# A change to a kernel

A Trainium2 kernel in raw Bass. Each change is traced through the code before it is run; then its result is given, and at the end why.

## The inputs

From the reference program:

~~~python
kernel_name = 'mk_conv_attn_hybrid_d2_conv_nchw384_r4_ec6125'
~~~

The reference program's inputs, by name, type and shape:

~~~text
x: float32 [16, 96, 16, 16]
L0_conv_weight_coord: float32 [1, 4, 2]
L0_conv_radius: float32 [1, 4, 1, 1]
L0_conv_weights: float32 [1, 96, 4]
L1_attn_w_attn: float32 [96, 288]
L1_attn_w_proj: float32 [96, 96]
L1_ffn_W1: float32 [384, 96]
L1_ffn_b1: float32 [384]
L1_ffn_W2: float32 [96, 384]
L1_ffn_b2: float32 [96]
~~~

## The kernel

This version passes the check below. Parts that the changes do not touch are left out, as marked.

~~~python
from contextlib import ExitStack
import numpy as np
import concourse.bass as bass
from concourse import mybir
F32 = mybir.dt.float32
BF16 = mybir.dt.bfloat16
ALU = mybir.AluOpType
ACT = mybir.ActivationFunctionType
AX = mybir.AxisListType
ds = bass.ds
P = 128
B, C, SIDE = 16, 96, 16
T = SIDE * SIDE
NT = T // P
HEADS = 6
HD = C // HEADS
KSIZE = 11
POINTS = 4
PAIRS = B // 2
HID = 4 * C
HC = HID // P
QGROUPS = 5
GB = B // QGROUPS
GT = GB * T
FIRST = 2 * T
SPANS = [slice(0, FIRST), slice(FIRST, GT)]
TILES = [range(0, FIRST // P), range(FIRST // P, GT // P)]
GN_GROUP = 3
W1_ROWS = HID // QGROUPS
W2_ROWS = C // QGROUPS
GN_EPS, LN_EPS, Q_EPS, QB = 1e-5, 1e-5, 1e-5, 128.0
NEG = -1e30
SLOTS = [(0, 0), (0, 1), (0, 2), (1, 0), (1, 1), (2, 0)]
KROWS = len(SLOTS) * HD
GN_COLS = [slice(0, 2), slice(2, 4), slice(4, 8), slice(8, B)]
X_LOADS = [slice(0, 2), slice(2, 4), slice(4, 8), slice(8, 12), slice(12, B)]
LN2_COLS = [slice(g * GB * NT, (g + 1) * GB * NT) for g in range(QGROUPS)]
RING = 6
FIRST_ORDER = [(5, 4, 6), (4, 5, 6, 2, 3), (1, 2, 3, 5, 6)]
def shape_constants():
    lin = np.linspace(-1.0, 1.0, KSIZE).astype(np.float32)
    pad = KSIZE // 2
    row = np.arange(P)
    ix, o = row % SIDE, np.arange(SIDE)
    dx = ix[:, None] - o[None] + pad
    gx = np.where((dx >= 0) & (dx < KSIZE), lin[np.clip(dx, 0, KSIZE - 1)], np.float32(1e30))
    gy = []
    for half in range(NT):
        iy = half * (P // SIDE) + row // SIDE
        dy = iy[:, None] - o[None] + pad
        gy.append(np.where((dy >= 0) & (dy < KSIZE), lin[np.clip(KSIZE - 1 - dy, 0, KSIZE - 1)], np.float32(1e30)))
    inv = (1.0 / np.float32(10000.0) ** (np.arange(0, HD, 2, dtype=np.float32) / np.float32(HD))).astype(np.float32)
    ang = np.repeat(np.arange(T, dtype=np.float32)[:, None] * inv[None], 2, axis=1)
    sign = np.where(np.arange(HD) % 2 == 0, -1.0, 1.0).astype(np.float32)
    lay = lambda t: np.tile(t.reshape(NT, P, 1, HD), (1, 1, 2 * HEADS, 1)).transpose(1, 0, 2, 3).reshape(P, -1)
    parts = [gx, gy[0], gy[1], lay(np.cos(ang)), lay(np.sin(ang) * sign)]
    return np.ascontiguousarray(np.concatenate([a.astype(np.float32) for a in parts], axis=1))
N_GRID = SIDE + NT * SIDE
N_ROPE = NT * 2 * C
O_COS, O_SIN = N_GRID, N_GRID + N_ROPE
N_CONST = N_GRID + 2 * N_ROPE
def build(nc, x, x_tok, cone_row, conv_w, w_attn, w_proj, w1, b1, w2, b2, const, out):
    x_v = x.rearrange("b c h w -> c b (h w)")
    out_v = out.rearrange("b c h w -> c b (h w)")
    with ExitStack() as ctx:
        def sb(name, shape, dt=F32):
            return ctx.enter_context(nc.sbuf_tensor(name, shape, dt))
        def sem(name):
            return ctx.enter_context(nc.semaphore(name))
        xn_ring = sb("xn_ring", [C, 2, 2, T])
        tok = sb("tok", [P, B, NT, C])
        xs_ring = sb("xs_ring", [P, 2, POINTS, NT, 2, C])
        toep = sb("toep", [P, POINTS, NT, SIDE, SIDE])
        cst = sb("cst", [P, N_CONST])
        cone_bc = sb("cone_bc", [P, POINTS * 3])
        same = sb("same", [C, C])
        cw_bc = sb("cw_bc", [P, POINTS, C])
        grid_t = sb("grid_t", [P, POINTS, N_GRID])
# ... lines 79 to 88 left out
        gn_mv = sb("gn_mv", [C, B, 2])
        gn_tmp = sb("gn_tmp", [C, 3, B])
        gn_mean = sb("gn_mean", [C, B])
# ... lines 92 to 125 left out
        w1_b = sb("w1_b", [C + 1, HID])
        w2_b = sb("w2_b", [P, HC, C])
        w_sum = sb("w_sum", [P, 2, QGROUPS])
        w_mean = sb("w_mean", [P, 2, QGROUPS])
        b2_s = sb("b2_s", [C, 1])
# ... lines 131 to 150 left out
        bank = ctx.enter_context(nc.psum_tensor("bank", [P, 8, 512], F32))
        s_xall = [sem(f"s_xall{i}") for i in range(len(X_LOADS))]
        s_cone_row = sem("s_cone_row")
        s_offsets = sem("s_offsets")
        s_xs0 = sem("s_xs0")
        s_weights = sem("s_weights")
        s_xtok = [sem(f"s_xtok{i}") for i in range(4)]
# ... lines 158 to 165 left out
        s_cw = sem("s_cw")
# ... lines 167 to 172 left out
        s_gsq = sem("s_gsq")
# ... lines 174 to 178 left out
        s_toep = sem("s_toep")
# ... lines 180 to 182 left out
        s_gnsteps = sem("s_gnsteps")
# ... lines 184 to 191 left out
        s_xnt = sem("s_xnt")
        s_xs = sem("s_xs")
        s_cv = sem("s_cv")
# ... lines 195 to 269 left out
        def gn_sums(k, moment):
            first = GN_COLS[k].start + B * moment
            n = GN_COLS[k].stop - GN_COLS[k].start
            return bank[0:C, 4, first:first + n]
        def load_x_all(eng, k):
            eng.dma_start(x_all[:, X_LOADS[k], :], x_v[:, X_LOADS[k], :]).then_inc(s_xall[k], 16)
        def x2_bank(g, part):
            return {(0, 0): 0, (0, 1): 1, (1, 0): 2, (1, 1): 1}.get((g, part), 7)
        def wait(eng, semaphore, count):
            if isinstance(count, int) and count <= 0:
                return
            eng.wait_ge(semaphore, count)
        def run(step, start, last):
            for n in range(start, last):
                step(0, n)
        @block.sync
        def _(sp):
            load_x_all(sp, 0)
            sp.dma_start(cw_bc[:].rearrange("p k c -> p (k c)"), conv_w.broadcast_to([P, POINTS * C])).then_inc(s_cw, 16)
            sp.dma_start(wa[:], w_attn).then_inc(s_wa, 16)
            def load_tokens(k):
                sp.dma_start(tok[:, 4 * k:4 * k + 4, :, :], x_tok[:, 4 * k:4 * k + 4, :, :]).then_inc(s_xtok[k], 16)
            load_x_all(sp, 3)
            load_tokens(0)
            sp.wait_ge(s_ones16, 1)
            sp.dma_start(stack[KROWS:KROWS + 1, :, :, 1, :].rearrange("o r h n -> o (r h) n"), ones16[:]
                         ).then_inc(s_kones, 16)
            sp.dma_start(cst[:, O_COS:N_CONST], const[:, O_COS:N_CONST]).then_inc(s_ropet, 16)
            for k in range(1, 4):
                load_tokens(k)
            sp.dma_start(wp[:], w_proj).then_inc(s_weights, 16)
            sp.wait_ge(s_xn, PAIRS)
            def stack_image(b):
                slot = b % RING
                sp.wait_ge(s_p0, b + 1)
                sp.wait_ge(s_p1, b + 1)
                sp.wait_ge(s_p2, b + 1)
                wait(sp, s_sk, HEADS * (b - RING + 1))
                for r, (kp, qp) in enumerate(SLOTS):
                    q_part = parts[0:C, ds((b * 6 + qp) * T, T)]
                    src = bass.AP(q_part.tensor, q_part.offset, [q_part.ap[0], [(3 + kp - qp) * T, 2], [1, T]])
                    dst = stack[r * HD:(r + 1) * HD, slot, :, :, :].rearrange("d h s n -> d (h s n)")
                    sp.dma_start(dst, src).then_inc(s_stack[slot], 16)
            def max_row(b):
                slot = b % RING
                sp.wait_ge(s_mtc, b + 1)
                for t in range(NT):
                    sp.dma_start(stack[KROWS:KROWS + 1, slot, :, 0, t * P:(t + 1) * P],
                                 nmax_t[t * HEADS:(t + 1) * HEADS, b % 2, :]).then_inc(s_mrow[slot], 16)
            for b in range(RING):
                stack_image(b)
            max_row(0)
            max_row(1)
            for b in range(2, B):
                max_row(b)
                if b + RING - 2 < B:
                    stack_image(b + RING - 2)
            def store(g, batches, cols):
                n = batches.stop - batches.start
                sp.dma_start(out_v[:, batches, :], out_ring[:, g % 2, cols].rearrange("c (b n) -> c b n", b=n)
                             ).then_inc(s_store[g % 2], 16)
            for g in range(QGROUPS - 1):
                if g == QGROUPS - 2:
                    sp.wait_ge(s_last, 1)
                    sp.dma_start(out_v[:, B - 1, :], last_out).then_inc(s_last_store, 16)
                sp.wait_ge(s_out, 2 * (g + 1))
                store(g, slice(g * GB, (g + 1) * GB), slice(0, GT))
            g = QGROUPS - 1
            sp.wait_ge(s_out, 2 * g + 1)
            store(g, slice(g * GB, g * GB + FIRST // T), SPANS[0])
            sp.wait_ge(s_out, 2 * g + 2)
            store(g, slice(g * GB + FIRST // T, (g + 1) * GB), SPANS[1])
            sp.wait_ge(s_store[0], 16 * 4)
            sp.wait_ge(s_store[1], 16 * 2)
            sp.wait_ge(s_last_store, 16)
        @block.gpsimd
        def _(pool):
# ... lines 347 to 361 left out
            nc.gpsimd.affine_select(out=mask[:], in_=mask[:], compare_op=ALU.is_ge, fill=NEG, base=0,
                                    pattern=[[-1, P]], channel_multiplier=1)
            nc.gpsimd.memset(ones16[:], 1.0).then_inc(s_ones16, 1)
            nc.gpsimd.memset(clip_at[:, 0:1], QB - Q_EPS)
            nc.gpsimd.memset(clip_at[:, 1:2], -(QB - Q_EPS))
            nc.gpsimd.memset(ones[:], 1.0).then_inc(s_setup, 1)
            def gn_rstds(k):
                cols = GN_COLS[k]
                pool.wait_ge(s_gvar, k + 1)
                nc.gpsimd.tensor_tensor(gn_rstd[:, cols], gn_tmp[:, 2, cols], mhalf[0:C, cols],
                                        ALU.pow).then_inc(s_grstd, 1)
            pool.wait_ge(s_cone_row, 16)
            pool.wait_ge(s_offsets, 16)
            at = cone_bc[:, 0:2 * POINTS].rearrange("p (q k) -> p q k", k=2)
            for k, cols in enumerate((slice(0, SIDE), slice(SIDE, N_GRID))):
                n = cols.stop - cols.start
                last = nc.gpsimd.tensor_tensor(
                    grid_t[:, :, cols], cst[:, cols].unsqueeze(1).broadcast_to([P, POINTS, n]),
                    at[:, :, k].unsqueeze(2).broadcast_to([P, POINTS, n]), ALU.subtract)
            last.then_inc(s_grid, 1)
            pool.wait_ge(s_grid, 1)
            nc.gpsimd.tensor_scalar(grid_n[:], grid_t[:], -1.0, None, ALU.mult).then_inc(s_grid, 1)
            gn_rstds(0)
            nc.gpsimd.memset(v_ring[:], 1.0).then_inc(s_vones, 1)
            gn_rstds(1)
            gn_rstds(2)
            def sines(i, n0, u):
                b = 2 * (n0 + 2 * i) + u
                wait(pool, s_qk, b + 1)
                wait(pool, s_rope, b - 1)
                swapped = qk_ring[:, u, :].rearrange("p (n t) -> p n t", t=2)[:, :, ::-1]
                nc.gpsimd.tensor_tensor(rs_ring[:, u, :].rearrange("p (n t) -> p n t", t=2), swapped,
                                        cst[:, O_SIN:O_SIN + N_ROPE].rearrange("p (n t) -> p n t", t=2),
                                        ALU.mult).then_inc(s_rsin, 1)
            def third(i, n0, u):
                b = 2 * (n0 + 2 * i) + u
                wait(pool, s_p1, b + 1)
                nc.gpsimd.tensor_tensor(parts_v[:, ds(2 * b, 2), 2, :], rest_ring[:, u], parts_v[:, ds(2 * b, 2), 1, :],
                                        ALU.subtract).then_inc(s_p2, 1)
            def ln_rstds(i, n0):
                wait(pool, s_lnvar, n0 + 2 * i + 1)
                nc.gpsimd.tensor_tensor(ln_rstd[:, n0 % 2, :], ln_var[:, n0 % 2, :], mhalf[:, 0:4],
                                        ALU.pow).then_inc(s_lnrstd, 1)
# ... lines 405 to 470 left out
            def limit_part(g):
                pool.wait_ge(s_sc2, g + 1)
                y = y2_ring[:, g % 2, SPANS[1]]
                lo, hi = lim2[0:C, g % 2, 2:3], lim2[0:C, g % 2, 1:2]
                nc.gpsimd.tensor_scalar(y, y, hi, lo, ALU.min, ALU.max).then_inc(s_clip2b, 1)
            second_rstd(3)
            second_norm(3)
# ... lines 478 to 482 left out
                limit_part(g)
        @block.scalar
        def _(act):
            act.dma_start(cone_bc[:], cone_row.broadcast_to([P, POINTS * 3])).then_inc(s_cone_row, 16)
            act.dma_start(cst[:, 0:N_GRID], const[:, 0:N_GRID]).then_inc(s_offsets, 16)
            load_x_all(act, 1)
            load_x_all(act, 2)
            load_x_all(act, 4)
            act.dma_start(w1_b[0:C, :], w1).then_inc(s_weights, 16)
            act.dma_start(w2_b[:], w2).then_inc(s_weights, 16)
            act.dma_start(w1_b[C:C + 1, :], b1.rearrange("(o c) -> o c", o=1)).then_inc(s_weights, 16)
            act.dma_start(b2_s[:], b2.rearrange("(c o) -> c o", o=1), allow_slow_non_contiguous=True).then_inc(s_weights, 16)
            def normalise(i, n0):
                j, s = n0 + 2 * i, n0 % 2
                wait(act, s_xnt, j - 1)
                for u in range(2):
                    b = 2 * j + u
                    last = nc.scalar.activation(xn_ring[:, s, u, :],
                                                x_all[:, ds(b, 1), :].rearrange("c o n -> c (o n)"), ACT.Identity,
                                                bias=gn_shift[:, ds(b, 1)], scale=gn_rstd[:, ds(b, 1)])
                last.then_inc(s_xn, 1)
            def cone_relu(p):
                act.wait_ge(s_cone, p + 1)
                m = toep[:, p].rearrange("p t y x -> p (t y x)")
                nc.scalar.activation(m, m, ACT.Relu).then_inc(s_toep, 1)
            def qkv_out(i, n0, u):
                b = 2 * (n0 + 2 * i) + u
# ... lines 510 to 520 left out
            def second_cast(i, n0, u):
                b = 2 * (n0 + 2 * i) + u
                wait(act, s_rest, b + 1)
                nc.scalar.copy(parts_v[:, ds(2 * b, 2), 1, :], rest_ring[:, u]).then_inc(s_p1, 1)
# ... lines 525 to 561 left out
            normalise(0, 0)
            cone_relu(0)
            cone_relu(1)
            act.wait_ge(s_gshift, 2)
            normalise(0, 1)
            cone_relu(2)
            cone_relu(3)
            act.wait_ge(s_wac, 1)
            nc.scalar.copy(wa[:], bank[0:C, 6, 0:3 * C]).then_inc(s_wacopy, 1)
            act.wait_ge(s_gshift, 3)
# ... lines 572 to 589 left out
            def values(b):
                nc.scalar.copy(v_ring[:, b % 2, :, :, 0:HD].rearrange("p t h d -> p (t h) d"),
                               v_all[:, b, :, :].rearrange("p t (h d) -> p (t h) d", d=HD)).then_inc(s_v, 1)
            def sums_out(b):
                act.wait_ge(s_pv, b + 1)
                wait(act, s_otr, b - 1)
                nc.scalar.copy(o_ring[:, b % 2, :], bank[0:C, 7, :]).then_inc(s_o, 1)
# ... lines 597 to 688 left out
        def _(dve):
# ... lines 690 to 695 left out
            def gn_stats(batches):
                for b in batches:
                    for k in range(len(X_LOADS)):
                        if b == X_LOADS[k].start:
                            dve.wait_ge(s_xall[k], 16)
                    nc.vector.bn_stats(gn_st[:, b, :], x_all[:, b, :]).then_inc(s_gst, 1)
            def gn_channels(k):
                cols = GN_COLS[k]
                for b in range(cols.start, cols.stop):
                    dve.wait_ge(s_gst, b + 1)
                    last = nc.vector.bn_aggr(gn_mv[:, b, :], gn_st[:, b, :])
                last.then_inc(s_gmv, 1)
            def gn_means(k):
                cols = GN_COLS[k]
                dve.wait_ge(s_gps, 2 * k + 1)
                nc.vector.tensor_scalar(gn_mean[:, cols], gn_sums(k, 0), 1.0 / GN_GROUP, None,
                                        ALU.mult).then_inc(s_gnsteps, 1)
                dve.wait_ge(s_gnsteps, 3 * k + 1)
                nc.vector.tensor_tensor(gn_tmp[:, 0, cols], gn_mv[:, cols, 0], gn_mean[:, cols],
                                        ALU.subtract).then_inc(s_gnsteps, 1)
                dve.wait_ge(s_gnsteps, 3 * k + 2)
                nc.vector.tensor_tensor(gn_tmp[:, 1, cols], gn_tmp[:, 0, cols], gn_tmp[:, 0, cols],
                                        ALU.mult).then_inc(s_gnsteps, 1)
                dve.wait_ge(s_gnsteps, 3 * k + 3)
                nc.vector.tensor_tensor(gn_tmp[:, 0, cols], gn_tmp[:, 1, cols], gn_mv[:, cols, 1],
                                        ALU.add).then_inc(s_gsq, 1)
            def gn_vars(k):
                cols = GN_COLS[k]
                dve.wait_ge(s_gps, 2 * k + 2)
                nc.vector.tensor_scalar(gn_tmp[:, 2, cols], gn_sums(k, 1), 1.0 / GN_GROUP,
                                        GN_EPS, ALU.mult, ALU.add).then_inc(s_gvar, 1)
            def cone(p):
                gx = grid_t[:, p, 0:SIDE].unsqueeze(1).broadcast_to([P, NT * SIDE, SIDE])
                gy = grid_t[:, p, SIDE:N_GRID].unsqueeze(2).broadcast_to([P, NT * SIDE, SIDE])
                nc.vector.tensor_tensor(toep[:, p].rearrange("p t y x -> p (t y) x"), gx, gy,
                                        ALU.add).then_inc(s_cone, 1)
            def gn_shifts(k):
                cols = GN_COLS[k]
                dve.wait_ge(s_grstd, k + 1)
                nc.vector.scalar_tensor_tensor(gn_shift[:, cols], gn_mean[:, cols], -1.0, gn_rstd[:, cols],
                                               ALU.mult, ALU.mult).then_inc(s_gshift, 1)
            def weigh(i, n0):
                j, s = n0 + 2 * i, n0 % 2
                dve.wait_ge(s_xnt, j + 1)
                wait(dve, s_cv, j - 1)
                src = bank[:, s, 0:NT * 2 * C].rearrange("p (k c) -> p k c", c=C)
                for p in range(POINTS):
                    w = cw_bc[:, p, :].unsqueeze(1).broadcast_to([P, NT * 2, C])
                    last = nc.vector.tensor_tensor(xs_ring[:, s, p].rearrange("p t b c -> p (t b) c"), src, w, ALU.mult)
                last.then_inc(s_xs, 1)
            def weigh_first(p):
                src = bank[:, 0, 0:NT * 2 * C].rearrange("p (k c) -> p k c", c=C)
                w = cw_bc[:, p, :].unsqueeze(1).broadcast_to([P, NT * 2, C])
                nc.vector.tensor_tensor(xs_ring[:, 0, p].rearrange("p t b c -> p (t b) c"), src, w,
                                        ALU.mult).then_inc(s_xs0 if p < POINTS - 1 else s_xs, 1)
            dve.wait_ge(s_cone_row, 16)
            nc.vector.reciprocal(nrinv[:, 0, :], cone_bc[:, 2 * POINTS:3 * POINTS]).then_inc(s_rinv, 1)
            dve.wait_ge(s_rinv, 1)
            nc.vector.tensor_scalar(nrinv[:, 1, :], nrinv[:, 0, :], -1.0, None, ALU.mult).then_inc(s_rinv, 1)
            gn_stats(range(0, 2))
            gn_channels(0)
            gn_means(0)
            dve.wait_ge(s_grid, 2)
            nc.vector.tensor_tensor(grid_t[:], grid_t[:], grid_n[:], ALU.max).then_inc(s_grid, 1)
            dve.wait_ge(s_rinv, 2)
            dve.wait_ge(s_grid, 3)
            nc.vector.tensor_tensor(grid_t[:], grid_t[:], nrinv[:, 1, :].unsqueeze(2).broadcast_to(
                [P, POINTS, N_GRID]), ALU.mult).then_inc(s_grid, 1)
            gn_vars(0)
            gn_stats(range(2, 4))
            gn_channels(1)
            dve.wait_ge(s_grid, 4)
            nc.vector.tensor_scalar(grid_t[:, :, SIDE:N_GRID], grid_t[:, :, SIDE:N_GRID], 1.0, None,
                                    ALU.add).then_inc(s_grid, 1)
            gn_means(1)
            gn_shifts(0)
            dve.wait_ge(s_grid, 5)
            cone(0)
            gn_vars(1)
            cone(1)
            dve.wait_ge(s_cw, 16)
            dve.wait_ge(s_xnt, 1)
            weigh_first(0)
            gn_shifts(1)
            weigh_first(1)
            cone(2)
            weigh_first(2)
            cone(3)
            weigh_first(3)
            gn_stats(range(4, 8))
            gn_channels(2)
            weigh(0, 1)
            gn_means(2)
            gn_stats(range(8, 10))
            gn_vars(2)
            gn_stats(range(10, 12))
            gn_shifts(2)
            def cosines(i, n0, u):
                b = 2 * (n0 + 2 * i) + u
                dve.wait_ge(s_qk, b + 1)
                wait(dve, s_rope, b - 1)
                nc.vector.tensor_tensor(rc_ring[:, u, :], qk_ring[:, u, :], cst[:, O_COS:O_COS + N_ROPE],
                                        ALU.mult).then_inc(s_rcos, 1)
            def second_parts(i, n0, u):
                b = 2 * (n0 + 2 * i) + u
                dve.wait_ge(s_p0, b + 1)
                wait(dve, s_p2, b - 1)
                nc.vector.tensor_tensor(rest_ring[:, u], bank[0:C, 7, :].rearrange("c (s n) -> c s n", s=2),
                                        parts_v[:, ds(2 * b, 2), 0, :], ALU.subtract).then_inc(s_rest, 1)
            def add_conv(i, n0):
                q = n0 + 2 * i
                if q % 2 == 0:
                    dve.wait_ge(s_xtok[q // 2], 16)
                dve.wait_ge(s_cv, q + 1)
                t_q = tok[:, ds(2 * q, 2), :, :]
                src = bank[:, 2 + n0 % 2, 0:NT * 2 * C].rearrange("p (t b c) -> p b t c", t=NT, b=2)
                if q == 0:
                    nc.vector.tensor_tensor(tok[:, 0:2, 0, :], bank[:, 2, 0:2 * C].rearrange("p (b c) -> p b c", b=2),
                                            tok[:, 0:2, 0, :], ALU.add)
                    t_q = tok[:, 0:2, 1, :]
                    src = bank[:, 5, 0:2 * C].rearrange("p (b c) -> p b c", b=2)
                nc.vector.tensor_tensor(t_q, src, t_q, ALU.add).then_inc(s_tok, 1)
            def ln_stats(i, n0):
                q, s = n0 + 2 * i, n0 % 2
                wait(dve, s_tok, q + 1)
                for t in range(4):
                    last = nc.vector.bn_stats(ln_st[:, s, t, :], tok[:, ds(2 * q + t // 2, 1), t % 2, :]
                                              .rearrange("p o c -> p (o c)"))
                last.then_inc(s_lnst, 1)
                wait(dve, s_lnst, q + 1)
                for t in range(4):
                    last = nc.vector.bn_aggr(ln_mv[:, s, t, :], ln_st[:, s, t, :])
                last.then_inc(s_lnmv, 1)
                dve.wait_ge(s_lnmv, q + 1)
                nc.vector.tensor_scalar(ln_var[:, s, :], ln_mv[:, s, :, 1], LN_EPS, None, ALU.add).then_inc(s_lnvar, 1)
# ... lines 831 to 999 left out
            def hidden_partial(g):
                dve.wait_ge(s_am1, g + 1)
                nc.vector.tensor_reduce(gmax1[:, 0:1], amax1[:, 0:6 if g == 0 else 5], op=ALU.max, axis=AX.X).then_inc(s_gm1, 1)
# ... lines 1003 to 1037 left out
            def output_max(g, part):
                dve.wait_ge(s_y2, 2 * g + part + 1)
                return nc.vector.tensor_reduce(amax2[0:C, part:part + 1], y2_ring[:, g % 2, SPANS[part]],
                                               op=ALU.max, axis=AX.X, apply_absolute_value=True)
            def output_partial(g):
                dve.wait_ge(s_am2, g + 1)
                nc.vector.tensor_reduce(gmax2[0:C, 0:1], amax2[0:C, :], op=ALU.max, axis=AX.X).then_inc(s_gm2, 1)
            def output_top(g):
                dve.wait_ge(s_row2, g + 1)
                nc.vector.tensor_reduce(top2[:], bank[0:1, 6 if g < QGROUPS - 2 else 7, 0:C], op=ALU.max, axis=AX.X).then_inc(s_top2, 1)
            def output_bounds(g):
                dve.wait_ge(s_all2, g + 1)
                bounds(C, bank[0:C, 6 if g < QGROUPS - 2 else 7, 0:1], gmax2[0:C, :], lim2[0:C, g % 2, :],
                       (s_bd2, s_sc2), g + 1)
            def limit_last(g):
                y = y2_ring[:, g % 2, SPANS[0]]
                dve.wait_ge(s_sc2, g + 1)
                lo, hi = lim2[0:C, g % 2, 2:3], lim2[0:C, g % 2, 1:2]
                nc.vector.tensor_scalar(y, y, hi, lo, ALU.min, ALU.max).then_inc(s_clip2, 1)
            def scaled_output(g, part):
                if g >= QGROUPS - 2 and part == 1:
                    dve.wait_ge(s_clip2b, g - QGROUPS + 3)
                else:
                    dve.wait_ge(s_clip2, g + 1)
                dve.wait_ge(s_t2t, g + 1)
                wait(dve, s_store[g % 2], 16 * (g // 2))
                cols = SPANS[part]
                n = cols.stop - cols.start
                if g == QGROUPS - 1:
                    t = bank[0:C, 2 + part, 0:n]
                elif g == QGROUPS - 2:
                    t = bank[0:C, part, 0:n]
                else:
                    t = bank[0:C, 7, :] if part == 0 else bank[0:C, 6, T:2 * T]
                nc.vector.scalar_tensor_tensor(out_ring[:, g % 2, cols], y2_ring[:, g % 2, cols], lim2[0:C, g % 2, 0:1], t,
                                               ALU.mult, ALU.add).then_inc(s_out, 1)
# ... lines 1074 to 1123 left out
            output_top(f)
            output_max(g, 0)
            output_bounds(f)
            limit_last(f)
            output_max(g, 1).then_inc(s_am2, 1)
            output_partial(g)
            scaled_output(f, 0)
            output_top(g)
            scaled_output(f, 1)
            output_bounds(g)
            limit_last(g)
            scaled_output(g, 0)
            scaled_output(g, 1)
        @block.tensor
        def _(pe):
            def gn_mean_sums(k):
                cols = GN_COLS[k]
                pe.wait_ge(s_gmv, k + 1)
                nc.tensor.matmul(gn_sums(k, 0), same[:], gn_mv[:, cols, 0], start=True, stop=True).then_inc(s_gps, 1)
            def gn_var_sums(k):
                cols = GN_COLS[k]
                pe.wait_ge(s_gsq, k + 1)
                nc.tensor.matmul(gn_sums(k, 1), same[:], gn_tmp[:, 0, cols],
                                 start=True, stop=True).then_inc(s_gps, 1)
            def warm_up(count):
                for k in range(count):
                    nc.tensor.matmul(bank[:, 7, 0:P], ident[:], ident[:], start=True, stop=True)
            pe.wait_ge(s_ident, 1)
            warm_up(8)
            pe.wait_ge(s_same, 2)
            gn_mean_sums(0)
            warm_up(1)
            gn_var_sums(0)
            warm_up(2)
            gn_mean_sums(1)
            warm_up(1)
            gn_var_sums(1)
            warm_up(1)
            def transpose_pair(i, n0):
                j, s = n0 + 2 * i, n0 % 2
                pe.wait_ge(s_xn, j + 1)
                wait(pe, s_xs, j - 1)
                for t in range(NT):
                    for u in range(2):
                        k = 2 * t + u
                        last = nc.tensor.transpose(bank[:, s, k * C:(k + 1) * C], xn_ring[:, s, u, t * P:(t + 1) * P],
                                                   ident[0:C, 0:C])
                last.then_inc(s_xnt, 1)
            def convolve(i, n0, t, k):
                s = n0 % 2
                dst = bank[:, 2 + s, t * 2 * C:(t + 1) * 2 * C]
                for p in range(POINTS):
                    w = toep[:, p, k].rearrange("p y x -> p (y x)")[:, t * P:(t + 1) * P]
                    last = nc.tensor.matmul(dst, w, xs_ring[:, s, p, k].rearrange("p b c -> p (b c)"),
                                            start=(k == 0 and p == 0), stop=(k == NT - 1 and p == POINTS - 1))
                return last
            def transpose_qk(i, n0, u):
                b = 2 * (n0 + 2 * i) + u
                pe.wait_ge(s_rope, b + 1)
                wait(pe, s_rest, b)
                for side in range(2):
                    for t in range(NT):
                        last = nc.tensor.transpose(bank[0:C, 7, side * T + t * P:side * T + (t + 1) * P],
                                                   qr_ring[:, u, (2 * t + side) * C:(2 * t + side + 1) * C], ident[:])
                last.then_inc(s_qkt, 1)
            def project_qkv(i, n0, u):
                b = 2 * (n0 + 2 * i) + u
                if u == 0:
                    pe.wait_ge(s_lt, n0 + 2 * i + 1)
                wait(pe, s_qk, b)
                wait(pe, s_vc, b)
                for t in range(NT):
                    last = nc.tensor.matmul(bank[:, 5 + t, 0:3 * C],
                                            lt_ring[:, n0 % 2, (2 * u + t) * P:(2 * u + t + 1) * P], wa[:],
                                            start=True, stop=True)
                last.then_inc(s_qkv, 1)
            def transpose_ln(i, n0):
                pe.wait_ge(s_xl, n0 + 2 * i + 1)
                wait(pe, s_lt, n0 + 2 * i)
                for t in range(4):
                    last = nc.tensor.transpose(bank[0:C, 4, t * P:(t + 1) * P], xl_ring[:, n0 % 2, t, :], ident[:])
                last.then_inc(s_xlt, 1)
            def weight_sums():
                pe.wait_ge(s_wsum, 2)
                nc.tensor.matmul(bank[0:C, 6, 0:QGROUPS], ones[0:C, 0:C], w_sum[0:C, 0, :], start=True, stop=True)
                nc.tensor.matmul(bank[:, 6, QGROUPS:2 * QGROUPS], ones[:], w_sum[:, 1, :], start=True,
                                 stop=True).then_inc(s_wps, 1)
            transpose_pair(0, 0)
            pe.wait_ge(s_wa, 16)
            pe.wait_ge(s_centre, 1)
            nc.tensor.matmul(bank[0:C, 6, 0:3 * C], centre[:], wa[:], start=True, stop=True).then_inc(s_wac, 1)
            def step_a(i, n0):
                j = n0 + 2 * i
                pe.wait_ge(s_xs, j + 1)
                wait(pe, s_tok, j - 1)
                convolve(i, n0, 0, 0)
                if n0 == 1:
                    gn_mean_sums(2)
                    convolve(i, n0, 0, 1)
                    gn_var_sums(2)
                    convolve(i, n0, 1, 0)
                    transpose_pair(i, n0 + 1)
                    convolve(i, n0, 1, 1).then_inc(s_cv, 1)
                    transpose_ln(i, n0 - 1)
                    return
                if n0 == 2:
                    pe.wait_ge(s_lt, 1)
                    gn_mean_sums(3)
# ... lines 1232 to 1244 left out
                if n0 == 2:
                    transpose_qk(i, n0 - 2, 0)
                    convolve(i, n0, 1, 1).then_inc(s_cv, 1)
                    pe.wait_ge(s_gvar, 4)
                    transpose_ln(i, n0 - 1)
                else:
                    transpose_ln(i, n0 - 1)
                    convolve(i, n0, 1, 1).then_inc(s_cv, 1)
                transpose_qk(i, n0 - 2, 1)
                project_qkv(i, n0 - 1, 0)
            def convolve_first(p):
                pe.wait_ge(s_toep, p + 1)
                pe.wait_ge(*((s_xs0, p + 1) if p < POINTS - 1 else (s_xs, 1)))
                for t in range(NT):
                    for k in range(NT):
                        w = toep[:, p, k].rearrange("p y x -> p (y x)")[:, t * P:(t + 1) * P]
                        last = nc.tensor.matmul(bank[:, 2 + 3 * t, 0:2 * C], w,
                                                xs_ring[:, 0, p, k].rearrange("p b c -> p (b c)"),
                                                start=(p == 0 and k == 0),
                                                stop=(p == POINTS - 1 and k == NT - 1))
                return last
            convolve_first(0)
            convolve_first(1)
            transpose_pair(0, 1)
            convolve_first(2)
            convolve_first(3).then_inc(s_cv, 1)
            run(step_a, 1, PAIRS - 1)
            def scores_q(b, g):
                slot = b % RING
                if g == 0:
                    pe.wait_ge(s_stack[slot], 16 * len(SLOTS) * (b // RING + 1))
                wait(pe, s_max, 2 * b + g)
                for h in range(3 * g, 3 * g + 3):
                    if h == 2 and b in (1, 2):
                        pe.wait_ge(s_mtc, b)
                    for t in range(NT):
                        first, size = t * P, (t + 1) * P
                        nc.tensor.matmul(bank[:, h % 3, first:first + size],
                                         stack[0:KROWS, slot, h, 0, t * P:(t + 1) * P],
                                         stack[0:KROWS, slot, h, 1, 0:size], start=True, stop=False)
                        last = nc.tensor.matmul(bank[:, h % 3, first + t * P:first + size], ident16[:], mask16[:],
                                                start=False, stop=True)
                    last.then_inc(s_sq, 1)
# ... lines 1288 to 1489 left out
            def second_product(g, part, k):
                if k == 0:
                    wait(pe, s_y2, 2 * (g - 1) + part + 1)
                    if part == 1:
                        wait(pe, s_out, 2 * min(g, QGROUPS - 2))
                if g < QGROUPS - 1:
                    pe.wait_ge(s_h, 2 * g + (part + 1 if g else 2))
                else:
                    pe.wait_ge(s_h, 2 * g + (1, 2, 3, 4, 4, 5)[HC * part + k])
                n = SPANS[part].stop - SPANS[part].start
                m = nc.tensor.matmul(bank[0:C, 5 + part, 0:n], w2_b[:, k, :], h_ring[:, g % 2, k, SPANS[part]],
                                     start=(k == 0), stop=(k == HC - 1))
                if k == HC - 1:
                    m.then_inc(s_f2, 1)
            def residual(g):
                if g < QGROUPS - 2:
                    pe.wait_ge(s_x2c, 2 * min(g + 3, QGROUPS))
                    pe.wait_ge(s_y2, 2 * (g + 1))
                    wait(pe, s_out, 2 * g)
                elif g == QGROUPS - 2:
                    pe.wait_ge(s_clip1, 2 * (QGROUPS - 1) + 2)
                else:
                    pe.wait_ge(s_clip1, 2 * g + 4)
                for part in range(2):
                    for i, k in enumerate(TILES[part]):
                        if g < QGROUPS - 2:
                            dst = bank[0:C, 7 - part, part * T + i * P:part * T + (i + 1) * P]
                        else:
                            dst = bank[0:C, 2 * (g - QGROUPS + 2) + part, i * P:(i + 1) * P]
                        last = nc.tensor.transpose(dst, tok[:, GB * g + k // NT, k % NT, :], ident[:])
                last.then_inc(s_t2t, 1)
            def output_row(g):
                pe.wait_ge(s_gm2, g + 1)
                if g == QGROUPS - 2:
                    pe.wait_ge(s_x2c, 2 * QGROUPS)
                    pe.wait_ge(s_out, 2 * g)
                elif g == QGROUPS - 1:
                    pe.wait_ge(s_bd2, g)
                nc.tensor.transpose(bank[0:1, 6 if g < QGROUPS - 2 else 7, 0:C], gmax2[0:C, 0:1], ident[0:C, 0:C]).then_inc(s_row2, 1)
            def output_all(g):
                pe.wait_ge(s_top2, g + 1)
                nc.tensor.matmul(bank[0:C, 6 if g < QGROUPS - 2 else 7, 0:1], ones[0:1, 0:C], top2[:], start=True,
                                 stop=True).then_inc(s_all2, 1)
# ... lines 1533 to 1574 left out
            for k in range(HC):
                second_product(g, 0, k)
            residual(g - 1)
            second_product(g, 1, 0)
            second_product(g, 1, 1)
            output_row(g - 1)
            second_product(g, 1, 2)
            residual(g)
            output_all(g - 1)
            pe.wait_ge(s_clip1, 2 * g + 5)
            for t in range(NT):
                last = nc.tensor.transpose(bank[0:C, 4, t * P:(t + 1) * P], tok[:, B - 1, t, :], ident[:])
            last.then_inc(s_t2last, 1)
            output_row(g)
            output_all(g)
LAYOUTS = {
    "cone_row": lambda i: np.concatenate([i["L0_conv_weight_coord"].reshape(1, 2 * POINTS),
                                          i["L0_conv_radius"].reshape(1, POINTS)], axis=1),
    "x_tok": lambda i: i["x"].reshape(B, C, NT, P).transpose(3, 0, 2, 1),
    "L0_conv_weights": lambda i: i["L0_conv_weights"].transpose(0, 2, 1).reshape(1, POINTS * C),
    "L1_ffn_W1": lambda i: i["L1_ffn_W1"].transpose(1, 0),
    "L1_ffn_W2": lambda i: i["L1_ffn_W2"].reshape(C, HC, P).transpose(2, 1, 0),
}
_INS = ["x", "x_tok", "cone_row", "L0_conv_weights", "L1_attn_w_attn", "L1_attn_w_proj",
        "L1_ffn_W1", "L1_ffn_b1", "L1_ffn_W2", "L1_ffn_b2"]
def kernel(**inputs):
    import numpy as _np
    import concourse.bacc as _bacc
    from concourse import mybir as _mybir
    from concourse.bass_utils import run_bass_kernel_spmd as _run
    nc = _bacc.Bacc("TRN2", target_bir_lowering=False, num_devices=1)
    arrays, args = {}, []
    for name in _INS:
        a = _np.ascontiguousarray(LAYOUTS[name](inputs) if name in LAYOUTS else inputs[name])
        arrays[f"in_{name}"] = a
        args.append(nc.dram_tensor(f"in_{name}", a.shape, _mybir.dt.from_np(a.dtype), kind="ExternalInput").ap())
    table = shape_constants()
    arrays["in_const"] = table
    args.append(nc.dram_tensor("in_const", table.shape, _mybir.dt.float32, kind="ExternalInput").ap())
    args.append(nc.dram_tensor("out_0", (B, C, SIDE, SIDE), _mybir.dt.float32, kind="ExternalOutput").ap())
    build(nc, *args)
    r = _run(nc, [arrays], core_ids=[0])
    return r.results[0]["out_0"]
~~~

## The check

Each version is built for the chip and then run in the instruction-level simulator with its race detector on. The run must end, and the outputs must be finite and agree with the reference within bounds. A version can fail by a data race, a semaphore race, a deadlock, NaN or inf, wrong values, a read of memory that it has not written, or a refusal by the build. The simulator fills memory that was never written with NaN and refuses most reads of bytes that still belong to an earlier tile. The race detector takes semaphore waits and drains, with what follows from them, as order. Queue order serves between TensorE's matmuls and transposes, except in the row-tile case below; on another engine it does not order a compute instruction's write after an earlier compute instruction's read, whatever the distance. It also counts as data races, when nothing orders them, two engines on one PSUM bank and 32-partition quadrant, reads included; two matmuls from different row tiles of one tiling mode into one bank and quadrant; and two Pool instructions in which different Q7 cores both read or both write the same 16 partitions, the cores being counted from each operand's start partition. A wait on an engine's compute instruction covers its earlier compute instructions. Most reads of SBUF or PSUM bytes last written under another tensor's name are refused, padding included.

## Change 1, to the kernel above

~~~diff
--- before.py
+++ after.py
@@ -59,7 +59,7 @@
 N_ROPE = NT * 2 * C
 O_COS, O_SIN = N_GRID, N_GRID + N_ROPE
 N_CONST = N_GRID + 2 * N_ROPE
-def build(nc, x, x_tok, cone_row, conv_w, w_attn, w_proj, w1, b1, w2, b2, const, out):
+def build(nc, x, x_tok, cone_in, conv_w, w_attn, w_proj, w1, b1, w2, b2, const, out):
     x_v = x.rearrange("b c h w -> c b (h w)")
     out_v = out.rearrange("b c h w -> c b (h w)")
     with ExitStack() as ctx:
@@ -72,7 +72,8 @@
         xs_ring = sb("xs_ring", [P, 2, POINTS, NT, 2, C])
         toep = sb("toep", [P, POINTS, NT, SIDE, SIDE])
         cst = sb("cst", [P, N_CONST])
-        cone_bc = sb("cone_bc", [P, POINTS * 3])
+        cone_tab = sb("cone_tab", [P, N_GRID + POINTS * 3])
+        cone_bc = cone_tab[:, N_GRID:N_GRID + POINTS * 3]
         same = sb("same", [C, C])
         cw_bc = sb("cw_bc", [P, POINTS, C])
         grid_t = sb("grid_t", [P, POINTS, N_GRID])
@@ -151,7 +152,6 @@
         bank = ctx.enter_context(nc.psum_tensor("bank", [P, 8, 512], F32))
         s_xall = [sem(f"s_xall{i}") for i in range(len(X_LOADS))]
         s_cone_row = sem("s_cone_row")
-        s_offsets = sem("s_offsets")
         s_xs0 = sem("s_xs0")
         s_weights = sem("s_weights")
         s_xtok = [sem(f"s_xtok{i}") for i in range(4)]
@@ -298,6 +298,10 @@
             for k in range(1, 4):
                 load_tokens(k)
             sp.dma_start(wp[:], w_proj).then_inc(s_weights, 16)
+            sp.dma_start(w1_b[0:C, :], w1).then_inc(s_weights, 16)
+            sp.dma_start(w2_b[:], w2).then_inc(s_weights, 16)
+            sp.dma_start(w1_b[C:C + 1, :], b1.rearrange("(o c) -> o c", o=1)).then_inc(s_weights, 16)
+            sp.dma_start(b2_s[:], b2.rearrange("(c o) -> c o", o=1), allow_slow_non_contiguous=True).then_inc(s_weights, 16)
             sp.wait_ge(s_xn, PAIRS)
             def stack_image(b):
                 slot = b % RING
@@ -371,19 +375,31 @@
                 nc.gpsimd.tensor_tensor(gn_rstd[:, cols], gn_tmp[:, 2, cols], mhalf[0:C, cols],
                                         ALU.pow).then_inc(s_grstd, 1)
             pool.wait_ge(s_cone_row, 16)
-            pool.wait_ge(s_offsets, 16)
             at = cone_bc[:, 0:2 * POINTS].rearrange("p (q k) -> p q k", k=2)
             for k, cols in enumerate((slice(0, SIDE), slice(SIDE, N_GRID))):
                 n = cols.stop - cols.start
                 last = nc.gpsimd.tensor_tensor(
-                    grid_t[:, :, cols], cst[:, cols].unsqueeze(1).broadcast_to([P, POINTS, n]),
+                    grid_t[:, :, cols], cone_tab[:, cols].unsqueeze(1).broadcast_to([P, POINTS, n]),
                     at[:, :, k].unsqueeze(2).broadcast_to([P, POINTS, n]), ALU.subtract)
             last.then_inc(s_grid, 1)
             pool.wait_ge(s_grid, 1)
             nc.gpsimd.tensor_scalar(grid_n[:], grid_t[:], -1.0, None, ALU.mult).then_inc(s_grid, 1)
             gn_rstds(0)
+            def gn_steps(k):
+                cols = GN_COLS[k]
+                pool.wait_ge(s_gnsteps, 3 * k + 1)
+                nc.gpsimd.tensor_tensor(gn_tmp[:, 0, cols], gn_mv[:, cols, 0], gn_mean[:, cols],
+                                        ALU.subtract).then_inc(s_gnsteps, 1)
+                pool.wait_ge(s_gnsteps, 3 * k + 2)
+                nc.gpsimd.tensor_tensor(gn_tmp[:, 1, cols], gn_tmp[:, 0, cols], gn_tmp[:, 0, cols],
+                                        ALU.mult).then_inc(s_gnsteps, 1)
+                pool.wait_ge(s_gnsteps, 3 * k + 3)
+                nc.gpsimd.tensor_tensor(gn_tmp[:, 0, cols], gn_tmp[:, 1, cols], gn_mv[:, cols, 1],
+                                        ALU.add).then_inc(s_gsq, 1)
+            gn_steps(1)
+            gn_rstds(1)
             nc.gpsimd.memset(v_ring[:], 1.0).then_inc(s_vones, 1)
-            gn_rstds(1)
+            gn_steps(2)
             gn_rstds(2)
             def sines(i, n0, u):
                 b = 2 * (n0 + 2 * i) + u
@@ -483,15 +499,10 @@
                 limit_part(g)
         @block.scalar
         def _(act):
-            act.dma_start(cone_bc[:], cone_row.broadcast_to([P, POINTS * 3])).then_inc(s_cone_row, 16)
-            act.dma_start(cst[:, 0:N_GRID], const[:, 0:N_GRID]).then_inc(s_offsets, 16)
+            act.dma_start(cone_tab[:], cone_in).then_inc(s_cone_row, 16)
             load_x_all(act, 1)
             load_x_all(act, 2)
             load_x_all(act, 4)
-            act.dma_start(w1_b[0:C, :], w1).then_inc(s_weights, 16)
-            act.dma_start(w2_b[:], w2).then_inc(s_weights, 16)
-            act.dma_start(w1_b[C:C + 1, :], b1.rearrange("(o c) -> o c", o=1)).then_inc(s_weights, 16)
-            act.dma_start(b2_s[:], b2.rearrange("(c o) -> c o", o=1), allow_slow_non_contiguous=True).then_inc(s_weights, 16)
             def normalise(i, n0):
                 j, s = n0 + 2 * i, n0 % 2
                 wait(act, s_xnt, j - 1)
@@ -562,10 +573,10 @@
             normalise(0, 0)
             cone_relu(0)
             cone_relu(1)
+            cone_relu(2)
+            cone_relu(3)
             act.wait_ge(s_gshift, 2)
             normalise(0, 1)
-            cone_relu(2)
-            cone_relu(3)
             act.wait_ge(s_wac, 1)
             nc.scalar.copy(wa[:], bank[0:C, 6, 0:3 * C]).then_inc(s_wacopy, 1)
             act.wait_ge(s_gshift, 3)
@@ -710,6 +721,8 @@
                 dve.wait_ge(s_gps, 2 * k + 1)
                 nc.vector.tensor_scalar(gn_mean[:, cols], gn_sums(k, 0), 1.0 / GN_GROUP, None,
                                         ALU.mult).then_inc(s_gnsteps, 1)
+                if k in (1, 2):
+                    return
                 dve.wait_ge(s_gnsteps, 3 * k + 1)
                 nc.vector.tensor_tensor(gn_tmp[:, 0, cols], gn_mv[:, cols, 0], gn_mean[:, cols],
                                         ALU.subtract).then_inc(s_gnsteps, 1)
@@ -743,10 +756,12 @@
                     w = cw_bc[:, p, :].unsqueeze(1).broadcast_to([P, NT * 2, C])
                     last = nc.vector.tensor_tensor(xs_ring[:, s, p].rearrange("p t b c -> p (t b) c"), src, w, ALU.mult)
                 last.then_inc(s_xs, 1)
-            def weigh_first(p):
-                src = bank[:, 0, 0:NT * 2 * C].rearrange("p (k c) -> p k c", c=C)
+            def weigh_point(j, p):
+                if p == 0:
+                    dve.wait_ge(s_xnt, j + 1)
+                src = bank[:, j, 0:NT * 2 * C].rearrange("p (k c) -> p k c", c=C)
                 w = cw_bc[:, p, :].unsqueeze(1).broadcast_to([P, NT * 2, C])
-                nc.vector.tensor_tensor(xs_ring[:, 0, p].rearrange("p t b c -> p (t b) c"), src, w,
+                nc.vector.tensor_tensor(xs_ring[:, j, p].rearrange("p t b c -> p (t b) c"), src, w,
                                         ALU.mult).then_inc(s_xs0 if p < POINTS - 1 else s_xs, 1)
             dve.wait_ge(s_cone_row, 16)
             nc.vector.reciprocal(nrinv[:, 0, :], cone_bc[:, 2 * POINTS:3 * POINTS]).then_inc(s_rinv, 1)
@@ -755,41 +770,43 @@
             gn_stats(range(0, 2))
             gn_channels(0)
             gn_means(0)
+            gn_vars(0)
             dve.wait_ge(s_grid, 2)
             nc.vector.tensor_tensor(grid_t[:], grid_t[:], grid_n[:], ALU.max).then_inc(s_grid, 1)
             dve.wait_ge(s_rinv, 2)
             dve.wait_ge(s_grid, 3)
             nc.vector.tensor_tensor(grid_t[:], grid_t[:], nrinv[:, 1, :].unsqueeze(2).broadcast_to(
                 [P, POINTS, N_GRID]), ALU.mult).then_inc(s_grid, 1)
-            gn_vars(0)
-            gn_stats(range(2, 4))
-            gn_channels(1)
             dve.wait_ge(s_grid, 4)
             nc.vector.tensor_scalar(grid_t[:, :, SIDE:N_GRID], grid_t[:, :, SIDE:N_GRID], 1.0, None,
                                     ALU.add).then_inc(s_grid, 1)
-            gn_means(1)
             gn_shifts(0)
             dve.wait_ge(s_grid, 5)
             cone(0)
+            gn_stats(range(2, 4))
+            gn_channels(1)
+            dve.wait_ge(s_cw, 16)
+            weigh_point(0, 0)
+            cone(1)
+            gn_means(1)
+            weigh_point(0, 1)
+            cone(2)
+            weigh_point(0, 2)
             gn_vars(1)
-            cone(1)
-            dve.wait_ge(s_cw, 16)
-            dve.wait_ge(s_xnt, 1)
-            weigh_first(0)
+            cone(3)
+            weigh_point(0, 3)
+            gn_stats(range(4, 6))
             gn_shifts(1)
-            weigh_first(1)
-            cone(2)
-            weigh_first(2)
-            cone(3)
-            weigh_first(3)
-            gn_stats(range(4, 8))
+            gn_stats(range(6, 8))
             gn_channels(2)
-            weigh(0, 1)
+            weigh_point(1, 0)
             gn_means(2)
+            for p in range(1, POINTS):
+                weigh_point(1, p)
+            gn_vars(2)
             gn_stats(range(8, 10))
-            gn_vars(2)
+            gn_shifts(2)
             gn_stats(range(10, 12))
-            gn_shifts(2)
             def cosines(i, n0, u):
                 b = 2 * (n0 + 2 * i) + u
                 dve.wait_ge(s_qk, b + 1)
@@ -809,11 +826,12 @@
                 dve.wait_ge(s_cv, q + 1)
                 t_q = tok[:, ds(2 * q, 2), :, :]
                 src = bank[:, 2 + n0 % 2, 0:NT * 2 * C].rearrange("p (t b c) -> p b t c", t=NT, b=2)
-                if q == 0:
-                    nc.vector.tensor_tensor(tok[:, 0:2, 0, :], bank[:, 2, 0:2 * C].rearrange("p (b c) -> p b c", b=2),
-                                            tok[:, 0:2, 0, :], ALU.add)
-                    t_q = tok[:, 0:2, 1, :]
-                    src = bank[:, 5, 0:2 * C].rearrange("p (b c) -> p b c", b=2)
+                if q < 2:
+                    first, second = ((2, 5), (3, 7))[q]
+                    t_q = tok[:, 2 * q:2 * q + 2, 0, :]
+                    nc.vector.tensor_tensor(t_q, bank[:, first, 0:2 * C].rearrange("p (b c) -> p b c", b=2), t_q, ALU.add)
+                    t_q = tok[:, 2 * q:2 * q + 2, 1, :]
+                    src = bank[:, second, 0:2 * C].rearrange("p (b c) -> p b c", b=2)
                 nc.vector.tensor_tensor(t_q, src, t_q, ALU.add).then_inc(s_tok, 1)
             def ln_stats(i, n0):
                 q, s = n0 + 2 * i, n0 % 2
@@ -1124,14 +1142,14 @@
             output_top(f)
             output_max(g, 0)
             output_bounds(f)
-            limit_last(f)
             output_max(g, 1).then_inc(s_am2, 1)
             output_partial(g)
+            limit_last(f)
+            output_top(g)
             scaled_output(f, 0)
-            output_top(g)
-            scaled_output(f, 1)
             output_bounds(g)
             limit_last(g)
+            scaled_output(f, 1)
             scaled_output(g, 0)
             scaled_output(g, 1)
         @block.tensor
@@ -1149,16 +1167,12 @@
                 for k in range(count):
                     nc.tensor.matmul(bank[:, 7, 0:P], ident[:], ident[:], start=True, stop=True)
             pe.wait_ge(s_ident, 1)
-            warm_up(8)
+            warm_up(14)
             pe.wait_ge(s_same, 2)
             gn_mean_sums(0)
-            warm_up(1)
+            warm_up(3)
             gn_var_sums(0)
-            warm_up(2)
-            gn_mean_sums(1)
-            warm_up(1)
-            gn_var_sums(1)
-            warm_up(1)
+            warm_up(14)
             def transpose_pair(i, n0):
                 j, s = n0 + 2 * i, n0 % 2
                 pe.wait_ge(s_xn, j + 1)
@@ -1217,15 +1231,6 @@
                 pe.wait_ge(s_xs, j + 1)
                 wait(pe, s_tok, j - 1)
                 convolve(i, n0, 0, 0)
-                if n0 == 1:
-                    gn_mean_sums(2)
-                    convolve(i, n0, 0, 1)
-                    gn_var_sums(2)
-                    convolve(i, n0, 1, 0)
-                    transpose_pair(i, n0 + 1)
-                    convolve(i, n0, 1, 1).then_inc(s_cv, 1)
-                    transpose_ln(i, n0 - 1)
-                    return
                 if n0 == 2:
                     pe.wait_ge(s_lt, 1)
                     gn_mean_sums(3)
@@ -1252,23 +1257,36 @@
                     convolve(i, n0, 1, 1).then_inc(s_cv, 1)
                 transpose_qk(i, n0 - 2, 1)
                 project_qkv(i, n0 - 1, 0)
-            def convolve_first(p):
-                pe.wait_ge(s_toep, p + 1)
-                pe.wait_ge(*((s_xs0, p + 1) if p < POINTS - 1 else (s_xs, 1)))
+            def convolve_point(j, p):
+                if j == 0:
+                    pe.wait_ge(s_toep, p + 1)
+                if p < POINTS - 1:
+                    pe.wait_ge(s_xs0, (POINTS - 1) * j + p + 1)
+                else:
+                    pe.wait_ge(s_xs, j + 1)
                 for t in range(NT):
+                    dst = bank[:, ((2, 5), (3, 7))[j][t], 0:2 * C]
                     for k in range(NT):
                         w = toep[:, p, k].rearrange("p y x -> p (y x)")[:, t * P:(t + 1) * P]
-                        last = nc.tensor.matmul(bank[:, 2 + 3 * t, 0:2 * C], w,
-                                                xs_ring[:, 0, p, k].rearrange("p b c -> p (b c)"),
-                                                start=(p == 0 and k == 0),
-                                                stop=(p == POINTS - 1 and k == NT - 1))
+                        last = nc.tensor.matmul(dst, w, xs_ring[:, j, p, k].rearrange("p b c -> p (b c)"),
+                                                start=(p == 0 and k == 0), stop=(p == POINTS - 1 and k == NT - 1))
                 return last
-            convolve_first(0)
-            convolve_first(1)
+            convolve_point(0, 0)
+            gn_mean_sums(1)
+            convolve_point(0, 1)
+            gn_var_sums(1)
+            convolve_point(0, 2)
+            convolve_point(0, 3).then_inc(s_cv, 1)
             transpose_pair(0, 1)
-            convolve_first(2)
-            convolve_first(3).then_inc(s_cv, 1)
-            run(step_a, 1, PAIRS - 1)
+            gn_mean_sums(2)
+            convolve_point(1, 0)
+            convolve_point(1, 1)
+            gn_var_sums(2)
+            convolve_point(1, 2)
+            transpose_pair(0, 2)
+            convolve_point(1, 3).then_inc(s_cv, 1)
+            transpose_ln(0, 0)
+            run(step_a, 2, PAIRS - 1)
             def scores_q(b, g):
                 slot = b % RING
                 if g == 0:
@@ -1575,12 +1593,12 @@
             for k in range(HC):
                 second_product(g, 0, k)
             residual(g - 1)
+            output_row(g - 1)
             second_product(g, 1, 0)
             second_product(g, 1, 1)
-            output_row(g - 1)
             second_product(g, 1, 2)
+            output_all(g - 1)
             residual(g)
-            output_all(g - 1)
             pe.wait_ge(s_clip1, 2 * g + 5)
             for t in range(NT):
                 last = nc.tensor.transpose(bank[0:C, 4, t * P:(t + 1) * P], tok[:, B - 1, t, :], ident[:])
@@ -1588,14 +1606,15 @@
             output_row(g)
             output_all(g)
 LAYOUTS = {
-    "cone_row": lambda i: np.concatenate([i["L0_conv_weight_coord"].reshape(1, 2 * POINTS),
-                                          i["L0_conv_radius"].reshape(1, POINTS)], axis=1),
+    "cone_in": lambda i: np.concatenate([shape_constants()[:, 0:N_GRID], np.broadcast_to(np.concatenate(
+        [i["L0_conv_weight_coord"].reshape(1, 2 * POINTS), i["L0_conv_radius"].reshape(1, POINTS)], axis=1),
+        (P, 3 * POINTS))], axis=1),
     "x_tok": lambda i: i["x"].reshape(B, C, NT, P).transpose(3, 0, 2, 1),
     "L0_conv_weights": lambda i: i["L0_conv_weights"].transpose(0, 2, 1).reshape(1, POINTS * C),
     "L1_ffn_W1": lambda i: i["L1_ffn_W1"].transpose(1, 0),
     "L1_ffn_W2": lambda i: i["L1_ffn_W2"].reshape(C, HC, P).transpose(2, 1, 0),
 }
-_INS = ["x", "x_tok", "cone_row", "L0_conv_weights", "L1_attn_w_attn", "L1_attn_w_proj",
+_INS = ["x", "x_tok", "cone_in", "L0_conv_weights", "L1_attn_w_attn", "L1_attn_w_proj",
         "L1_ffn_W1", "L1_ffn_b1", "L1_ffn_W2", "L1_ffn_b2"]
 def kernel(**inputs):
     import numpy as _np
~~~

### Trace

1. The diff in order.
 - `cone_row` becomes `cone_in`. The new tensor `cone_tab` [128, 60] holds the grid in columns 0:48 and the cone values in 48:60, with `cone_bc` as a slice of it. `s_offsets` goes.
 - Four weight loads move from the Activation queue to SP, still on `s_weights`.
 - Pool gains `gn_steps(1)` and `gn_steps(2)` (`gn_tmp`, `s_gnsteps`, `s_gsq`). The `v_ring` memset moves later.
 - On ScalarE, `cone_relu(2)` and `cone_relu(3)` move before the `s_gshift` 2 wait.
 - On VectorE, `gn_means` stops early for k = 1, 2. `weigh_point(j, p)` serves pairs 0 and 1. The startup is reordered. `add_conv` reads banks (2,5) or (3,7).
 - The VectorE tail is reordered.
 - On TensorE, warm-ups change, `convolve_point` covers pairs 0 and 1, and `step_a` starts at 2.
 - The TensorE tail is reordered. LAYOUTS and `_INS` change.

2. Input table: who fills `cone_tab`? N_GRID = 16 + 2·16 = 48, plus 12, gives 60 columns. The layout concatenates [128,48] and [128,12], the same shape. One DMA writes every byte and raises `s_cone_row` to 16. Pool and VectorE both wait for 16. `cst[:, 0:48]` is now unwritten, but printed readers start at `O_COS` = 48 or `O_SIN`. This closes.

3. Weights: `s_weights` still receives five increments of 16, or 80. On SP the loads follow only the `s_ones16` wait, which an early Pool memset meets, and precede `wait_ge(s_xn, PAIRS)`. The consumers' waits are left out; the total they can reach is unchanged.

4. Can two engines' increments of `s_gnsteps` mix? For k = 0 VectorE makes 1, 2, 3. `gn_means(1)` makes 4, then Pool makes 5 and 6 and raises `s_gsq` to 2. `gn_means(2)` makes 7 only after `s_gps` >= 5. That count comes from `gn_mean_sums(2)`, behind `gn_var_sums(1)`, which waits `s_gsq` >= 2. Pool's last step waits for 6 before raising `s_gsq`, so 7 cannot arrive early. Pool then makes 8 and 9. VectorE's k = 3 increment needs `s_gps` >= 7, behind `gn_var_sums(2)` and `s_gsq` 3. The increments of `s_gsq` are ordered by the same chain. No mix is possible.

5. Pool data: `gn_mv` and `gn_mean` are covered by waiting on VectorE's mean instruction, which follows the `bn_aggr` calls. Overwriting `gn_tmp[:, 0]` after reading it is held by the `s_gnsteps` >= 3k+3 wait. All operands are SBUF, start at partition 0 and span 96 partitions, so each Q7 core keeps its own partitions. The Trainium skill demands a semaphore wait where a core reads another's partitions; here waits stand anyway.

6. Startup deadlock?
 - `gn_vars(0)` needs only the k = 0 sums. `cone(0)` and `weigh_point(0,0)` then allow `convolve_point(0,0)`, after which `gn_mean_sums(1)` gives `s_gps` 3.
 - VectorE has already issued `cone(1)` and waits in `gn_means(1)`. It then runs `weigh_point(0,1)`, so `convolve_point(0,1)` passes with `s_toep` 2 and `s_xs0` 2.
 - Pool supplies `s_gsq` 2, so `gn_var_sums(1)` gives `s_gps` 4 and VectorE's `gn_vars(1)`, `cone(3)` and `weigh_point(0,3)` follow.
 - ScalarE runs all four relus without needing `s_gshift` 2. The old position of that wait would have been the danger, and it is now behind them.
 - Pair 1: `s_xn` 2 gives `transpose_pair(0,1)`, `s_xnt` 2 and `weigh_point(1,0)`. `gn_mean_sums(2)` comes before `convolve_point(1,0)`, so `gn_means(2)` is not blocked. `s_xs0` reaches 6 and `s_xs` 2.
 - `transpose_pair(0,2)` needs `s_xn` 3, from `s_gshift` 3. That follows `gn_vars(2)` and `gn_var_sums(2)`, which TensorE issued earlier. No cycle appears.

7. Bank 4: does a TensorE write meet a VectorE read? `gn_mean_sums(1)` waits `s_gmv` 2, after `gn_vars(0)` on VectorE. `gn_mean_sums(2)` waits `s_gmv` 3, after `gn_vars(1)`. Each variance sum waits on steps that follow its mean read. `transpose_ln(0,0)` waits `s_xl` 1, whose chain starts at `add_conv(0)`, which consumes `s_cv` and stands behind `gn_vars(2)` on VectorE. Closed, the LayerNorm chain being partly left out.

8. Banks 0 and 1: `transpose_pair(0,2)` rewrites bank 0 after `wait(pe, s_xs, 1)`, set by the last read of pair 0. Pair 3 needs `s_xs` 2 for bank 1. `weigh(0,2)` refills `xs_ring` slot 0 after `s_cv` 1.

9. Accumulation: the four convolution outputs lie in separate banks 2, 5, 3, 7, each with one `start` at p = 0, k = 0. The Trainium skill says that flag clears bits over its own bank, so interleaving the other banks is harmless. Warm-ups in bank 7 precede pair 1's group on TensorE. The layouts agree: 192 columns as (b c) for each t.

10. Bank 7 after pair 1: `add_conv(1)` reads it on VectorE. The next printed writer is `transpose_qk(0,0,0)`, with `wait_ge(s_rope, 1)` and no effective `s_rest` wait. Step 2's `s_tok` wait is only >= 1, so it does not cover pair 1. The rope chain goes through `cosines(0)` on VectorE; if `add_conv(1)` is issued before it, `s_rope` covers the read. The VectorE `step_a` order is left out. Bank 3's next use waits `s_tok` >= 2, and bank 5's waits `s_lt` >= 1, after `add_conv(0)`. Bank 7 stays a residual risk, with no printed line showing a failure.

11. Tail on TensorE, f = 3, g = 4: `output_row(3)` moves ahead of two matmuls that signal nothing, so no wait depends on those. `output_all(3)` needs `s_top2` 4 from `output_top(3)`, which needs only that row; putting it before `residual(4)` makes no cycle.

12. Tail on VectorE: `output_partial(4)` overwrites `gmax2` after `s_am2` 5, raised behind `output_bounds(3)`, so the earlier read is covered. `output_top(4)` rewrites `top2` after `s_row2` 5, issued behind `output_all(3)`. `output_row(4)` needs `s_gm2` 5 and `s_bd2` 4, both now earlier on VectorE, and no `s_out` from the delayed `scaled_output`. `lim2` slots 1 and 0 differ for f and g. `s_clip2` rises to 4 before `scaled_output(3,0)`. `s_out` keeps its order 7, 8, 9, 10.

13. Forecast: the handoffs traced close. The riskiest new access is VectorE's read of bank 7 in `add_conv(1)`; `pe.wait_ge(s_rope, b + 1)` guards it if that call precedes `cosines(0)`, the natural pipeline order. A pass is expected, with a bank race as the alternative.

Verdict before the run: it passes the check (chance of passing: 77 in 100).

### Result

The version passed the check. It also gave the right result on a Trainium2 chip.

## Why change 1 passed

A near version deadlocked:

~~~text
DeadlockException: Deadlock detected!
simulate(): machine quiescent with 55 timeline(s) still parked — deadlock:
  core 0 I-1371: parked on SemWait { wait: SyncWait { sync_type: semaphore, id: 136, ant_name: Some("s_gps"), wait_mode: sem_ge_imm, wait_value: Some(3), wait_reg: None }, receive_overhead_ns: 7 }
  core 0 I-2377: parked on SemWait { wait: SyncWait { sync_type: semaphore, id: 106, ant_name: Some("s_xs0"), wait_mode: sem_ge_imm, wait_value: Some(2), wait_reg: None }, receive_overhead_ns: 29 }
[cut]
~~~

From that version to this one:

~~~diff
--- before.py
+++ after.py
@@ -1143,12 +1143,12 @@
             output_max(g, 0)
             output_bounds(f)
-            limit_last(f)
             output_max(g, 1).then_inc(s_am2, 1)
             output_partial(g)
+            limit_last(f)
+            output_top(g)
             scaled_output(f, 0)
-            output_top(g)
-            scaled_output(f, 1)
             output_bounds(g)
             limit_last(g)
+            scaled_output(f, 1)
             scaled_output(g, 0)
             scaled_output(g, 1)
@@ -1273,6 +1273,6 @@
                 return last
             convolve_point(0, 0)
+            gn_mean_sums(1)
             convolve_point(0, 1)
-            gn_mean_sums(1)
             gn_var_sums(1)
             convolve_point(0, 2)
@@ -1594,10 +1594,10 @@
                 second_product(g, 0, k)
             residual(g - 1)
+            output_row(g - 1)
             second_product(g, 1, 0)
             second_product(g, 1, 1)
-            output_row(g - 1)
             second_product(g, 1, 2)
+            output_all(g - 1)
             residual(g)
-            output_all(g - 1)
             pe.wait_ge(s_clip1, 2 * g + 5)
             for t in range(NT):
~~~

The riskiest place is the order on TensorE between `gn_mean_sums(1)` and `convolve_point(0, 1)`. VectorE issues `gn_means(1)` before `weigh_point(0, 1)`, and `gn_means(1)` begins with `dve.wait_ge(s_gps, 2 * k + 1)`, a wait for 3. The third `s_gps` increment comes from `gn_mean_sums(1)`. `convolve_point(0, 1)` waits for `s_xs0` >= 2, which only `weigh_point(0, 1)` can raise. So the mean matmul has to precede that convolution in TensorE's queue. Here it does, straight after `convolve_point(0, 0)`, which needs only `s_toep` 1 and `s_xs0` 1.

The near version put `gn_mean_sums(1)` after `convolve_point(0, 1)`. Its message names both ends: I-1371 parked on `s_gps` >= 3 and I-2377 parked on `s_xs0` >= 2. The message names no code line, but those values fit VectorE in `gn_means(1)` and TensorE in `convolve_point(0, 1)`. The rule comes from the code and the message: an engine held at a wait does not reach the later instruction that would release its partner.

The same care holds for pair 1: `gn_mean_sums(2)` precedes `convolve_point(1, 0)`, while `gn_means(2)` stands between `weigh_point(1, 0)` and the other `weigh_point(1, p)`. The near diff's two tail hunks touch neither semaphore.

The trace in hindsight. Step 6 decided it: it runs `gn_mean_sums(1)`, `s_gps` 3, `weigh_point(0,1)` and `convolve_point(0,1)` in the needed order.

False in step 6: "The old position of that wait would have been the danger". With relus 2 and 3 behind `s_gshift` 2, `gn_shifts(1)` still needs only `gn_var_sums(1)`, which stands behind `convolve_point(0,1)` and so needs `s_toep` 2, already raised by the first two relus. That position delays; it closes no cycle (not run).

Step 10 rested on the left-out VectorE `step_a` and step 13 guessed "the natural pipeline order"; the pass settles that the detector found no bank 7 conflict. Steps 3, 7 and 12 also lean on unprinted consumers, the LayerNorm chain or `bounds`.

To carry over. When statistics matmuls are interleaved with per-point convolutions, check that each matmul stands on TensorE ahead of any convolution whose input VectorE produces after waiting for that matmul.
